# A change to a kernel

A Trainium2 kernel in raw Bass. Each change is traced through the code before it is run; then its result is given, and at the end why.

## The reference

~~~python
import numpy as np
import jax
import jax.numpy as jnp
def _softmax(x, axis=-1):
    return jax.nn.softmax(x, axis=axis)
def _gelu(x):
    return jax.nn.gelu(x, approximate=True)
def _silu(x):
    return jax.nn.silu(x)
def _sigmoid(x):
    return jax.nn.sigmoid(x)
def _layernorm(x, axis=-1, eps=1e-05):
    m = jnp.mean(x, axis=axis, keepdims=True)
    v = jnp.var(x, axis=axis, keepdims=True)
    return (x - m) / jnp.sqrt(v + eps)
def _scatter_add(tgt, idx, src, axis=0):
    return tgt.at[idx].add(src)
def _segment_sum(src, seg, n):
    return jax.ops.segment_sum(src, seg, n)
kernel_name = 'mk_prb_d1_jaxref_r8_c9dc63'
def setup_inputs(seed: int=0):
    np.random.seed(seed)
    _w = jnp.asarray
    def _L0_attn_setup():
        import jax, jax.numpy as jnp
        import numpy as np
        HEADS = 16
        SCALE = 8.0
        EPS = 1e-12
        def _l2norm(t):
            n = jnp.sqrt(jnp.sum(t * t, axis=-1, keepdims=True))
            return t / jnp.maximum(n, EPS)
        key = jax.random.key(seed)
        k0, k1, k2, k3, k4 = jax.random.split(key, 5)
        b, n, d = (1, 512, 128)
        w_scale = 1.0 / np.sqrt(d)
        return {'x': jax.random.normal(k0, (b, n, d), dtype=jnp.float32), 'Wq': jax.random.normal(k1, (d, d), dtype=jnp.float32) * w_scale, 'Wk': jax.random.normal(k2, (d, d), dtype=jnp.float32) * w_scale, 'Wv': jax.random.normal(k3, (d, d), dtype=jnp.float32) * w_scale, 'Wo': jax.random.normal(k4, (d, d), dtype=jnp.float32) * w_scale}
    _L0_attn_in = _L0_attn_setup()
    def _L0_ffn_setup():
        import jax, jax.numpy as jnp
        import numpy as np
        B, S, H, M, E, K = (4, 256, 128, 512, 8, 2)
        key = jax.random.key(seed)
        ks = jax.random.split(key, 6)
        x = jax.random.normal(ks[0], (B, S, H), dtype=jnp.float32)
        Wr = jax.random.normal(ks[1], (E, H), dtype=jnp.float32) * (1.0 / np.sqrt(H))
        W1 = jax.random.normal(ks[2], (E, M, H), dtype=jnp.float32) * np.sqrt(2.0 / (H + M))
        b1 = jax.random.normal(ks[3], (E, M), dtype=jnp.float32) * 1e-06
        W2 = jax.random.normal(ks[4], (E, H, M), dtype=jnp.float32) * np.sqrt(2.0 / (H + M))
        b2 = jax.random.normal(ks[5], (E, H), dtype=jnp.float32) * 1e-06
        return {'x': x, 'Wr': Wr, 'W1': W1, 'b1': b1, 'W2': W2, 'b2': b2}
    _L0_ffn_in = _L0_ffn_setup()
    _d = {'L0_attn_x': _L0_attn_in['x'], 'L0_attn_Wq': _L0_attn_in['Wq'], 'L0_attn_Wk': _L0_attn_in['Wk'], 'L0_attn_Wv': _L0_attn_in['Wv'], 'L0_attn_Wo': _L0_attn_in['Wo'], 'L0_ffn_Wr': _L0_ffn_in['Wr'], 'L0_ffn_W1': _L0_ffn_in['W1'], 'L0_ffn_b1': _L0_ffn_in['b1'], 'L0_ffn_W2': _L0_ffn_in['W2'], 'L0_ffn_b2': _L0_ffn_in['b2']}
    _x0 = _d['L0_attn_x']
    _d['L0_attn_x'] = jax.random.normal(jax.random.fold_in(jax.random.key(seed), 1), (16, 512, 128), dtype=_x0.dtype)
    del _x0
    return _d
def reference(L0_attn_x, L0_attn_Wq, L0_attn_Wk, L0_attn_Wv, L0_attn_Wo, L0_ffn_Wr, L0_ffn_W1, L0_ffn_b1, L0_ffn_W2, L0_ffn_b2):
    def _L0_attn_ref(x, Wq, Wk, Wv, Wo):
        import jax, jax.numpy as jnp
        import numpy as np
        HEADS = 16
        SCALE = 8.0
        EPS = 1e-12
        def _l2norm(t):
            n = jnp.sqrt(jnp.sum(t * t, axis=-1, keepdims=True))
            return t / jnp.maximum(n, EPS)
        b, n, d = x.shape
        h = HEADS
        dh = d // h
        def proj(W):
            y = jnp.einsum('bnd,df->bnf', x, W)
            return y.reshape(b, n, h, dh).transpose(0, 2, 1, 3)
        q, k, v = (proj(Wq), proj(Wk), proj(Wv))
        q = _l2norm(q)
        k = _l2norm(k)
        sim = jnp.einsum('bhid,bhjd->bhij', q, k) * SCALE
        mask_value = -jnp.finfo(sim.dtype).max
        causal = jnp.triu(jnp.ones((n, n), dtype=bool), 1)
        sim = jnp.where(causal, mask_value, sim)
        attn = jax.nn.softmax(sim, axis=-1)
        o = jnp.einsum('bhij,bhjd->bhid', attn, v)
        o = o.transpose(0, 2, 1, 3).reshape(b, n, d)
        return jnp.einsum('bnf,fd->bnd', o, Wo)
    def _L0_ffn_ref(x, Wr, W1, b1, W2, b2):
        import jax, jax.numpy as jnp
        import numpy as np
        B, S, H, M, E, K = (4, 256, 128, 512, 8, 2)
        logits = jnp.einsum('bsh,eh->bse', x, Wr)
        probs = jax.nn.softmax(logits, axis=-1)
        top_v, top_i = jax.lax.top_k(probs, K)
        top_v = top_v / jnp.sum(top_v, axis=-1, keepdims=True)
        out = jnp.zeros_like(x)
        for e in range(E):
            w_e = jnp.sum(jnp.where(top_i == e, top_v, 0.0), axis=-1)
            h = jnp.einsum('bsh,mh->bsm', x, W1[e]) + b1[e]
            h = jax.nn.gelu(h, approximate=False)
            y = jnp.einsum('bsm,hm->bsh', h, W2[e]) + b2[e]
            out = out + y * w_e[..., None]
        return out
    x = L0_attn_x
    xn = _layernorm(x, axis=-1)
    x = x + _L0_attn_ref(xn, L0_attn_Wq, L0_attn_Wk, L0_attn_Wv, L0_attn_Wo) + _L0_ffn_ref(xn, L0_ffn_Wr, L0_ffn_W1, L0_ffn_b1, L0_ffn_W2, L0_ffn_b2)
    return x
_drawn_inputs = setup_inputs
def setup_inputs(seed=0):
    import zlib
    import numpy as np
    out = dict(_drawn_inputs(seed))
    spreads = {}
    factors = {}
    for name, (base, spread) in spreads.items():
        noise = np.random.default_rng([zlib.crc32(name.encode()), seed]).standard_normal(out[name].shape)
        drawn = base * np.exp(spread * noise) if base else spread * noise
        out[name] = jnp.asarray(drawn.astype(out[name].dtype))
    for name, factor in factors.items():
        out[name] = (out[name] * factor).astype(out[name].dtype)
    return out
~~~

## The kernel

This version passes the check below. Parts that the changes do not touch are left out, as marked.

~~~python
from contextlib import ExitStack
import concourse.bass as bass
from concourse import mybir
P = 128
ALU = mybir.AluOpType
ACT = mybir.ActivationFunctionType
AX = mybir.AxisListType
F32 = mybir.dt.float32
F16 = mybir.dt.float16
I32 = mybir.dt.int32
U16 = mybir.dt.uint16
def build(nc, x, Wq, Wk, Wv, Wo, Wr, W1, b1, W2_, b2, out):
    NB, N, D = x.shape
    E, M, _ = W1.shape
    H, DH = 16, D // 16
    TB = N // P
    T = NB * TB
    QH, NQ = 4, H // 4
    MC = M // P
    TOPK = 2
    FJ = 2
    FT = FJ * P
    FSH = FT.bit_length() - 1
    FFN_TILES = (TOPK * NB * N + E * (FT - 1)) // FT
    SLOTS = FFN_TILES * FT
    HALF = NB // 2
    EARLY = (TOPK * HALF * N - E * (FT - 1) + FT - 1) // FT
    COVER = (TOPK * HALF * N + E * (FT - 1)) // FT
    RETURN0 = COVER + 2
    BACK0 = RETURN0 + 4
    MOVES = TB * TOPK
    MORE = MOVES + 1
    SENT = MOVES + MORE * (HALF - 1)
    LEAD = 4
    SCALE, NORM_EPS, LN_EPS = 8.0, 1e-12, 1e-5
    UP = 64.0
    NQK = 2 * H
    WV0, WEND = E + 2 * D, E + 3 * D
    B1C, W2C, B2C = M, M + MC, 2 * M + MC
    WX = B2C + D
    ST = 4 * TB
    SELECT = 11
    UN = 5
    UW = 1024
    CHUNK = E * FT // P
    PARTS = [(0, 0, P, P, N - P), (0, 0, 0, 0, P), (1, 1, P, P, N - P), (3, 1, 0, 3 * P, P), (2, 4, 0, 2 * P, 2 * P)]
    KEPT = [0, 2, 1, 3, 4]
    VW = 2 * DH + 2
    with ExitStack() as ctx:
        def sb(name, shape, dt=F32):
            return ctx.enter_context(nc.sbuf_tensor(name, shape, dt))
        def sem(name):
            return ctx.enter_context(nc.semaphore(name))
        def sems(names):
            return [sem(n) for n in names.split()]
        def pair(name):
            return [sem(f"{name}{s}") for s in range(2)]
        def dram(name, shape, dt=F32):
            return nc.dram_tensor(name, shape, dt).ap()
# ... lines 60 to 63 left out
        chunks = slot_x.rearrange("(c r) d -> c (r d)", r=CHUNK)
        identf = sb("identf", [P, P])
        identh = sb("identh", [P, P], F16)
        before = sb("before", [P, P], F16)
        ones = sb("ones", [P, P], F16)
        causal = sb("causal", [P, P])
        back = sb("back", [P, E])
        consti = sb("consti", [P, E + 1], I32)
        residue = sb("residue", [P, E], F16)
        wall = sb("wall", [P, WEND])
        wo = sb("wo", [P, D])
        wexp = sb("wexp", [P, E, WX])
        b1n = sb("b1n", [E * MC, P])
        acc = sb("acc", [P, T, D])
        blank = acc[:, T - CHUNK:T, :].rearrange("p t d -> p (t d)")
        my_expert = sb("my_expert", [P, E])
        my_chunk = sb("my_chunk", [P, E])
        chunk_i = sb("chunk_i", [P, E], I32)
        last_end = sb("last_end", [P, 2, E])
        pad_at = sb("pad_at", [P, 1], I32)
        xs = sb("xs", [P, 2, 2, TB, D])
        bst = sb("bst", [P, 2, TB, 6])
        mv = sb("mv", [P, 2, TB, 2])
        std = sb("std", [P, 2, TB])
        rstd = sb("rstd", [P, 2, TB])
        xns = sb("xns", [P, 2, TB, D])
        xts = sb("xts", [P, 2, 2, N])
        logits = sb("logits", [P, T, E])
        norms = sb("norms", [P, T, NQK])
        totals = xs[:, 0, 0].rearrange("p t d -> p (t d)").bitcast(F16)[:, 0:T * E].rearrange("p (c n) -> p c n", n=P)
        prob = sb("prob", [P, 2, UN, UW])
        flat_prob = prob[:].rearrange("p a u w -> p (a u w)")
        w1n = flat_prob[:, 0:M].rearrange("p (c d) -> p c d", c=MC)
        w2n = flat_prob[:, M:2 * M]
        sq = flat_prob[:, 2 * M:2 * M + 4 * TB * 2 * D].rearrange("p (a s t c) -> p a s t c", a=2, s=2, t=TB)
        split = flat_prob[:, 6 * UW:6 * UW + 2 * TB * D].bitcast(U16)\
            .rearrange("p (s t x d) -> p s t x d", s=2, t=TB, x=2)
# ... lines 101 to 112 left out
        upto = sb("upto", [P, 4, E])
# ... lines 114 to 153 left out
        psum = ctx.enter_context(nc.psum_tensor("psum", [P, 8, 512], F32))
# ... lines 155 to 158 left out
        ps_last = [ps_out, psum[:, 5, :]]
        ps_pick = psum[:, 5, 3 * D:3 * D + FFN_TILES]
        made = sem("made")
        w_in, wv_in, acc_in, b1_in, b2_in, wn_in = sems("w_in wv_in acc_in b1_in b2_in wn_in")
        rows_out = pair("rows_out")
        xs_in, cols_out = [pair("xs_in0"), pair("xs_in1")], [pair("cols_out0"), pair("cols_out1")]
        stats, mv_ready, std_ready, rstd_ready, xn_ready, split_done = sems("stats mv_ready std_ready rstd_ready xn_ready split_done")
        tr_done, xts_ready, joint_done, sq_ready, ss_ready = sems("tr_done xts_ready joint_done sq_ready ss_ready")
        norms_ready, halves, sel, selected = sems("norms_ready halves sel selected")
        blank_made, spared, pad_ready, padded = sems("blank_made spared pad_ready padded")
        wtr_done, wt_ready, btr_done, bt_ready = sems("wtr_done wt_ready btr_done bt_ready")
        r_step, counted, totals_read, placed = sems("r_step counted totals_read placed")
        routed = sem("routed")
        residue_ready, later_ready = sems("residue_ready later_ready")
        gap_exp, = sems("gap_exp")
        pick_ready, picked, plan_ready = sems("pick_ready picked plan_ready")
        xt_in, proj_done, rn_done, qn_done, proj_evac = sems("xt_in proj_done rn_done qn_done proj_evac")
        hi_done, dup_done = sems("hi_done dup_done")
        qk_turned = [sem(f"qk_turned{t}") for t in range(TB)]
# ... lines 178 to 185 left out
        def some(count):
            return not isinstance(count, int) or count > 0
        def counted_by(eng, count):
            return count if isinstance(count, int) else eng.to_reg(count)
        def known(i, value):
            return isinstance(i, int) and i == value
        def at(i, n=1):
            return slice(i, i + n) if isinstance(i, int) else bass.ds(i, n)
        def batch_rows(t, b):
            return t.rearrange("b (t p) d -> p (b t) d", p=P)[:, at(TB * b, TB), :]
        def batch_cols(b):
            return xn_cols.rearrange("b d n -> d b n")[:, at(b), :].rearrange("d b n -> d (b n)")
        def tile_rows(t, k):
            return t.rearrange("(u p) d -> p u d", p=P)[:, at(FJ * k, FJ), :]
        def stage_a(eng, step):
            for i in range(4):
                step(i, i % 2, i // 2)
            with eng.Fori(2, NB // 4 - 1) as j:
                step(2 * j, 0, j)
                step(2 * j + 1, 1, j)
            for i in range(NB // 2 - 2, NB // 2):
                step(i, i % 2, i // 2)
        def attention(eng, body, between, each=False):
            for b in range(HALF if each else 3):
                body(b, b % 2)
            if not each:
                with eng.Fori(1, HALF // 2 - 1) as i:
                    body(2 * i + 1, 1)
                    body(2 * i + 2, 0)
                body(HALF - 1, 1)
            between()
            body(HALF, 0, second=True)
            with eng.Fori(HALF // 2, NB // 2 - 2) as i:
                body(2 * i + 1, 1, second=True)
                body(2 * i + 2, 0, second=True)
            body(NB - 3, 1, second=True)
            body(NB - 2, 0, second=True)
            body(NB - 1, 1, second=True, last=True)
        def expert_tiles(eng, step):
            for k in range(4):
                step(k, k % 2)
            with eng.Fori(2, FFN_TILES // 2 - 1) as i:
                step(2 * i, 0)
                step(2 * i + 1, 1)
            for k in range(2 * (FFN_TILES // 2 - 1), FFN_TILES):
                step(k, k % 2)
        @block.sync
        def _(sp):
            def load_x(i, par):
                for s in range(2):
                    if some(2 * i + s - 3):
                        sp.wait_ge(xn_ready, 2 * i + s - 3)
                    sp.dma_start(xs[:, par, s], batch_rows(x, 2 * i + s)).then_inc(xs_in[par][s], 16)
            def load_weights(i):
                if some(2 * i):
                    sp.wait_ge(wtr_done, 2 * i)
                w1_e = W1.rearrange("e (c m) d -> m (e c) d", m=P)[:, at(MC * i, MC), :]
                sp.dma_start(w1n, w1_e).then_inc(wn_in, 16)
                w2_e = W2_.rearrange("e d m -> d e m")[:, at(i), :].rearrange("d e m -> d (e m)")
                sp.dma_start(w2n, w2_e).then_inc(wn_in, 16)
            def store(i, par):
                for s in range(2):
                    sp.wait_ge(split_done, 2 * i + s + 1)
                    sp.dma_start(batch_rows(xn_rows, 2 * i + s), split[:, s].rearrange("p t x d -> p t (x d)")).then_inc(rows_out[s], 16)
                for s in range(2):
                    sp.wait_ge(xts_ready, 2 * i + s + 1)
                    sp.dma_start(batch_cols(2 * i + s), xts[:, par, s]).then_inc(cols_out[par][s], 16)
            def step(i, par, j):
                if not known(i, 0):
                    store(i - 1, 1 - par)
                load_weights(i)
                if not (known(i, NB // 2 - 2) or known(i, NB // 2 - 1)):
                    load_x(i + 2, par)
# ... lines 259 to 265 left out
            def load_xt(b):
                if some(TB * b):
                    sp.wait_ge(proj_done, TB * b)
                sp.dma_start(xt[:], batch_cols(b)).then_inc(xt_in, 16)
            sp.wait_ge(cols_out[0][0], 16 * (NB // 4))
            load_xt(0)
            store(NB // 2 - 1, 1)
            sp.dma_start(b1n[:], b1.rearrange("e (c m) -> (e c) m", m=P)).then_inc(b1_in, 16)
            b2_all = b2.rearrange("e d -> (e d)").rearrange("(a e d) -> a e d", a=1, e=E).broadcast_to([P, E, D])
            sp.dma_start(wexp[:, :, B2C:WX], b2_all).then_inc(b2_in, 16)
            for k in range(2 * QH):
                r = 32 * (k % QH) + 2 * DH * (k // QH)
                sp.dma_start(wo[r:r + 2 * DH, :], Wo[2 * DH * k:2 * DH * (k + 1), :]).then_inc(wo_in, 16)
            sp.wait_ge(blank_made, 2)
            spare = slot_x[TOPK * T * P:SLOTS, :].rearrange("(p r) d -> p (r d)", p=P)
            sp.dma_start(spare, blank.bitcast(U16)[:, 0:2 * D * (SLOTS // P - TOPK * T)]).then_inc(spared, 16)
            for s in range(2):
                for par in range(2):
                    sp.wait_ge(cols_out[par][s], 16 * (NB // 4))
                sp.wait_ge(rows_out[s], 16 * (NB // 2))
            def load_rows(m, j):
                if some(8 * MOVES * (m - j)):
                    sp.wait_ge(moved[j], 8 * MOVES * (m - j))
                sp.dma_start(halves_of_rows[:, j, 0], batch_rows(xn_rows, m)).then_inc(rows_in[j], 16)
            sp.wait_ge(norms_ready, NB)
# ... lines 291 to 293 left out
            def turn_qk(b, t, par):
                tiles, units = counted_by(sp, TB * b + t + 1), counted_by(sp, UN * NQ * (b - 1))
                sp.wait_ge(made, 1)
                sp.wait_ge(dup_done, tiles)
                if some(b - 1):
                    sp.wait_ge(scored, units)
                sp.wait_ge(made, 1)
                to = qks[:, par].rearrange("p s q n -> p (s q) n")[:, :, t * P:(t + 1) * P]
                sp.dma_start_transpose(to, dup[:, t].rearrange("p s h c -> p (s h c)")).then_inc(qk_turned[t], 16)
            for t in range(TB):
                turn_qk(0, t, 0)
            def load_acc(first, tiles):
                acc_rows = x.rearrange("b (t p) d -> p (b t) d", p=P)
                sp.dma_start(acc[:, first:first + tiles, :], acc_rows[:, first:first + tiles, :]).then_inc(acc_in, 16)
            load_acc(0, T // 2)
            def store_out(m):
                sp.wait_ge(added, m + 1)
                sp.dma_start(batch_rows(out, m), acc[:, at(TB * m, TB), :]).then_inc(stored, 16)
            rows_at = {(1, 1): 2, (2, 1): 3, (3, 1): 4, (4, 1): 5, (5, 0): 6, (5, 3): 7, (6, 3): 8, (7, 3): 9}
            def rows_due(b, t):
                if (b, t) in rows_at:
                    load_rows(rows_at[b, t], rows_at[b, t] % 2)
            def load_tile(k, s):
                if some(k - 1):
                    sp.wait_ge(xgt_ready, k - 1)
                sp.dma_start_transpose(xg[:, s], slot_x[FT * k:FT * (k + 1), :] if isinstance(k, int)
                                       else slot_x[bass.ds(FT * k, FT), :]).then_inc(xg_in[s], 16)
            def first_tiles():
                for j in range(2):
                    sp.wait_ge(moved[j], 8 * MOVES * HALF)
                for k in range(2):
                    load_tile(k, k)
            def body(b, par, second=False, last=False):
# ... lines 327 to 337 left out
                else:
                    if not known(b, HALF):
                        count = counted_by(sp, MOVES * (b - 1))
                        sp.wait_ge(made, 1)
                        sp.wait_ge(combined, count)
                        store_out(b - HALF - 1)
                        store_out(b - 2)
            def store_tile(k, s):
                sp.wait_ge(ys_ready, k + 1)
                sp.dma_start(tile_rows(slot_y, k), ys[:, s]).then_inc(y_out[s], 16)
# ... lines 348 to 376 left out
            for h in range(2):
                sp.wait_ge(added, NB + h)
                first = TB * (NB - 1) + TB // 2 * h
                half = batch_rows(out, NB - 1)[:, TB // 2 * h:TB // 2 * (h + 1), :]
                sp.dma_start(half, acc[:, first:first + TB // 2, :]).then_inc(stored, 16)
            sp.wait_ge(stored, 16 * (NB + 1))
        @block.gpsimd
        def _(pool):
# ... lines 385 to 394 left out
            pool.memset(weight[:], 1.0)
            pool.memset(ones[:], 1.0).then_inc(made, 1)
            pool.wait_ge(made, 1)
            for m in (identf, identh):
                pool.affine_select(out=m[:], in_=m[:], compare_op=ALU.is_equal, fill=0.0, base=0,
                                   pattern=[[-1, P]], channel_multiplier=1)
            pool.affine_select(out=before[:], in_=before[:], compare_op=ALU.is_gt, fill=0.0, base=0,
                               pattern=[[1, P]], channel_multiplier=-1)
            pool.affine_select(out=causal[:], in_=causal[:], compare_op=ALU.is_ge, fill=0.0, base=0,
                               pattern=[[1, P]], channel_multiplier=-1).then_inc(made, 1)
            pool.affine_select(out=my_expert[:], in_=my_expert[:], compare_op=ALU.is_ge, fill=0.0, base=0,
                               pattern=[[-P // E, E]], channel_multiplier=1).then_inc(blank_made, 1)
            pool.tensor_copy(my_chunk[:], chunk_i[:])
            pool.tensor_copy(back[:], consti[:, 0:E])
            pool.tensor_copy(tile_at[:], consti[:, E:])
            pool.memset(weight[:, E - 1:E], 1.0 - E)
            pool.memset(weight[:, 2 * E - 1:2 * E], 1.0 - E)
            pool.memset(weight[:, 3 * E - 1:3 * E], 0.0)
            pool.memset(v[:, :, :, DH:DH + 1], 1.0)
            pool.wait_ge(blank_made, 1)
            pool.affine_select(out=my_expert[:], in_=my_expert[:], compare_op=ALU.is_gt, fill=0.0, base=P // E,
                               pattern=[[P // E, E]], channel_multiplier=-1)
            pool.memset(cnt[:], 0.0).then_inc(made, 1)
            pool.memset(blank, 0.0).then_inc(blank_made, 1)
            pool.wait_ge(residue_ready, 2)
            pool.wait_ge(xn_ready, 2)
            for c in range(T * E // P):
                same = residue[:].rearrange("p (a e) -> p a e", a=1).broadcast_to([P, T, E])
                ins = pool.affine_select(out=later[:, c], in_=same, compare_op=ALU.is_gt, fill=0.0, base=-P * c,
                                         pattern=[[E, T], [1, E]], channel_multiplier=-1)
            ins.then_inc(later_ready, 1)
            def sum_squares(i, par):
                if not (known(i, NB // 2 - 2) or known(i, NB // 2 - 1)):
                    count = counted_by(pool, 2 * i + 6)
                    pool.wait_ge(xn_ready, count)
                for s in range(2):
                    b = 2 * i + s
                    src = sq[:, par, s].rearrange("p t (h d) -> p t h d", d=DH)
                    count = counted_by(pool, TB * (b + 1))
                    pool.wait_ge(made, 1)
                    pool.wait_ge(sq_ready, count)
                    if some(b):
                        count = counted_by(pool, b)
                        pool.wait_ge(ss_ready, count)
                    pool.tensor_tensor(half_sums, src[:, :, :, 0:4], src[:, :, :, 4:8], ALU.add).then_inc(halves, 1)
                    pool.wait_ge(halves, 2 * b + 1)
                    pool.tensor_tensor(quarter_sums, half_sums[:, :, :, 0:2], half_sums[:, :, :, 2:4], ALU.add)\
                        .then_inc(halves, 1)
                    pool.wait_ge(halves, 2 * b + 2)
                    if some(b - 1):
                        pool.wait_ge(norms_ready, b - 1)
                    pool.tensor_tensor(sums[:, s], quarter_sums[:, :, :, 0], quarter_sums[:, :, :, 1], ALU.add)\
                        .then_inc(ss_ready, 1)
            def step(i, par, j):
                if not known(i, 0):
                    sum_squares(i - 1, 1 - par)
            stage_a(pool, step)
            sum_squares(NB // 2 - 1, 1)
            def pad_last_tiles():
                pool.wait_ge(pad_ready, 1)
                pool.wait_ge(spared, 16)
                pool.indirect_dma_start(chunks, bass.IndirectOffsetOnAxis(ap=pad_at[:], axis=0), blank.bitcast(U16), None)\
                    .then_inc(padded, 16)
            def move(m, j, o, back, early=False):
                if o == 0:
                    before_it = 8 * MOVES * ((NB + m if back else m) - j)
                    if some(before_it):
                        pool.wait_ge(moved[j], before_it)
                    if back:
                        pool.tensor_copy(idx[:, j], slots[:, at(TB * m, TB), :]).then_inc(idx_ready, 1)
                        count = counted_by(pool, m + 1)
                        pool.wait_ge(made, 1)
                        pool.wait_ge(idx_ready, count)
                        count = counted_by(pool, MOVES * (m - 1))
                        pool.wait_ge(made, 1)
                        if some(count):
                            pool.wait_ge(combined, count)
                    else:
                        pool.wait_ge(rows_in[j], 8 * (m - j) + 16)
                t, c = o // TOPK, o % TOPK
                done = slot_y[0:COVER * FT, :] if early else slot_y
                where = bass.IndirectOffsetOnAxis(ap=idx[:, j, t, c:c + 1] if back else slots[:, TB * m + t, c:c + 1], axis=0)
                if back:
                    pool.indirect_dma_start(rows[:, j, c, t, :], None, done, where).then_inc(moved[j], 16)
                else:
                    pool.indirect_dma_start(slot_x, where, halves_of_rows[:, j, 0, t, :], None).then_inc(moved[j], 16)
            def exps_done(count):
                count = counted_by(pool, count)
                pool.wait_ge(made, 1)
                pool.wait_ge(exp_done, count)
            def mask_inner(n, w, u):
                exps_done(UN * n + u + 1)
                p = prob[:, w % 2, KEPT[u], :].rearrange("p (r a c) -> p r a c", r=2, c=P)[:, :, 0:2]
                pool.affine_select(out=p, in_=p, compare_op=ALU.is_ge, fill=0.0, base=0,
                                   pattern=[[0, 2], [0, 2], [1, P]], channel_multiplier=-1).then_inc(masked, 1)
            def mask_first(n, w):
                exps_done(UN * n + 3)
                p = prob[:, w % 2, 0:2, :].rearrange("p u (r c) -> p (u r) c", r=2)[:, :, 0:P]
                pool.affine_select(out=p, in_=p, compare_op=ALU.is_ge, fill=0.0, base=0,
                                   pattern=[[0, QH], [1, P]], channel_multiplier=-1).then_inc(masked, 1)
            def send(b, w, place):
                turn_of = [(w, place) for w in range(NQ) for place in ((0, 1, 2) if w == NQ - 1 else (0, 2))]
                if (w, place) in turn_of:
                    piece = MOVES + MORE * (b - 1) + turn_of.index((w, place))
                    move(piece // MOVES, piece // MOVES % 2, piece % MOVES, False)
            def body(b, par, second=False, last=False):
# ... lines 501 to 503 left out
                for w in range(NQ):
                    n = NQ * b + w
                    for half in range(2):
# ... lines 507 to 516 left out
                        if known(b, 0) and slot == 3:
                            pool.wait_ge(routed, 1)
                            pool.wait_ge(padded, 16)
                        if not second and not known(b, 0):
                            send(b, w, 0 if half == 0 else 2)
# ... lines 522 to 529 left out
            def at_tile(k, phase):
                if phase == 0:
                    if some(k - 1):
                        count = counted_by(pool, k - 1)
                        pool.wait_ge(made, 1)
                        pool.wait_ge(y_done, count)
                elif phase == 3:
                    count = counted_by(pool, MC * (k + 1))
                    pool.wait_ge(made, 1)
                    pool.wait_ge(gelu_done, count)
                else:
                    count = counted_by(pool, 2 * k + phase)
                    pool.wait_ge(made, 1)
                    pool.wait_ge(hid_done, count)
            def paced(m, j, k, back):
                if back:
                    beats = ((0, 0), (0, 2), (1, 0), (1, 1), (2, 0), (2, 1), (2, 3), (3, 1)) if j == 0 else \
                        ((0, 2), (1, 0), (1, 2), (1, 3), (2, 1), (2, 3), (3, 0), (3, 2))
                else:
                    beats = (0, 0), (0, 1), (0, 3), (1, 0), (1, 2), (1, 3), (2, 1), (2, 2)
                for o in range(MOVES):
                    tile, phase = beats[o]
                    if some(k + tile + 1):
                        at_tile(k + tile, phase)
                    move(m, j, o, back, early=back)
# ... lines 555 to 563 left out
                    pool.wait_ge(y_out[s], 16 * ((COVER + 1 - s) // 2))
                for j in range(2):
                    paced(j, j, RETURN0 + 3 * j, True)
                with pool.Fori(1, HALF // 2) as i:
                    for j in range(2):
                        paced(2 * i + j, j, 7 * i + 3 * j + RETURN0, True)
            attention(pool, body, between, each=True)
        @block.scalar
        def _(act):
            def deviation(i):
                for s in range(2):
                    act.wait_ge(mv_ready, 2 * i + s + 1)
                    act.activation(std[:, s], mv[:, s, :, 1], ACT.Sqrt).then_inc(std_ready, 1)
            def part_rows(i, s):
                act.wait_ge(xn_ready, 2 * i + s + 1)
                if some(16 * i):
                    act.wait_ge(rows_out[s], 16 * i)
                act.copy(split[:, s], whole[:, s]).then_inc(split_done, 1)
            def squares(i, par, s):
                for t in range(TB):
                    tile = TB * (2 * i + s) + t
                    if t == 0 and some(2 * i + s - 3):
                        act.wait_ge(ss_ready, 2 * i + s - 3)
                    act.wait_ge(joint_done, tile + 1)
                    act.activation(sq[:, par, s, t, :], psum[:, 2 + t, E:WV0], ACT.Square)
                    act.copy(logits[:, at(tile), :], psum[:, 2 + t, 0:E].rearrange("p (a e) -> p a e", a=1))\
                        .then_inc(sq_ready, 1)
            def roots(i):
                for s in range(2):
                    act.wait_ge(ss_ready, 2 * i + s + 1)
                    act.activation(norms[:, at(TB * (2 * i + s), TB), :], sums[:, s], ACT.Sqrt, scale=1.0 / UP ** 2)\
                        .then_inc(norms_ready, 1)
            def step(i, par, j):
                for s in range(2):
                    act.wait_ge(tr_done, 2 * i + s + 1)
                    if some(16 * j):
                        act.wait_ge(cols_out[par][s], 16 * j)
                        act.wait_ge(joint_done, TB * (2 * i + s - 3))
                    act.copy(xts[:, par, s], psum[:, s, :]).then_inc(xts_ready, 1)
                part_rows(i, 0)
                if not (known(i, 0) or known(i, 1) or known(i, 2)):
# ... lines 605 to 612 left out
                for k in range(2):
                    act.wait_ge(wtr_done, 2 * i + k + 1)
                    w = wexp[:, at(i), k * W2C:k * W2C + M]
                    act.copy(w, psum[:, 6 + k, :].rearrange("p (a m) -> p a m", a=1)).then_inc(wt_ready, 1)
            deviation(0)
            stage_a(act, step)
# ... lines 619 to 622 left out
            def body(b, par, second=False, last=False):
                for q in range(NQ):
                    n = NQ * b + q
                    for u in range(UN):
                        act.wait_ge(scored, UN * n + u + 1)
                        if u == 0:
                            if some(n - 1):
                                act.wait_ge(pv_done, n - 1)
                        act.activation(prob[:, q % 2, KEPT[u], :], score[(q + u) % 2], ACT.Exp,
                                       scale=SCALE / UP ** 2).then_inc(exp_done, 1)
            def gelus(k, s):
                for c in range(MC):
                    if c % 2 == 0:
                        act.wait_ge(hid_done, 2 * k + c // 2 + 1)
                    if c == 0:
                        if some(k - 1):
                            act.wait_ge(y_done, k - 1)
                    act.activation(hs[:, s, c, :], psum[:, 2 * s + c // 2, (c % 2) * FT:(c % 2 + 1) * FT],
                                   ACT.Gelu, bias=ws[:, s, B1C + c:B1C + c + 1]).then_inc(gelu_done, 1)
            def between():
                act.wait_ge(selected, T // ST)
                act.activation(gapx[:, 0, :], gap[:], ACT.Exp).then_inc(gap_exp, 1)
                expert_tiles(act, gelus)
            attention(act, body, between)
# ... lines 647 to 649 left out
            def joint(i, par):
                for s in range(2):
                    pe.wait_ge(xts_ready, 2 * i + s + 1)
                    for t in range(TB):
                        tile = TB * (2 * i + s) + t
                        if some(tile - TB + 1):
                            pe.wait_ge(sq_ready, tile - TB + 1)
                        pe.matmul(psum[:, 2 + t, 0:WV0], xts[:, par, s, t * P:(t + 1) * P], wall[:, 0:WV0],
                                  start=True, stop=True).then_inc(joint_done, 1)
# ... lines 659 to 680 left out
            def project(b, t):
                tile = TB * b + t
                if t == 0:
                    pe.wait_ge(xt_in, 16 * (b + 1))
                if not known(b, 0):
                    if t == 1 and some(b - 2):
                        pe.wait_ge(added, b - 2)
                    pe.wait_ge(proj_evac, (tile, tile - 2, tile, tile - 2)[t])
                bank = psum[:, t, :] if known(b, 0) else ps_proj[t]
                pe.matmul(bank[:, 0:3 * D], xt[:, t * P:(t + 1) * P], wall[:, E:WEND],
                          start=True, stop=True).then_inc(proj_done, 1)
# ... lines 692 to 738 left out
            def out_project(b, projected):
                pe.wait_ge(ot_ready, b + 1)
                pe.wait_ge(proj_evac, projected)
                for t in range(TB):
                    mm = pe.matmul(ps_out[:, t * D:(t + 1) * D], ot[:, t * P:(t + 1) * P], wo[:],
                                   start=True, stop=True)
                mm.then_inc(outp_done, 1)
# ... lines 746 to 823 left out
                def hidden(k, s):
                    pe.wait_ge(xgt_ready, k + 1)
                    pe.wait_ge(w1_ready, k + 1)
                    if some(MC * (k - 1)):
                        pe.wait_ge(gelu_done, MC * (k - 1))
                    for c in range(MC):
                        mm = pe.matmul(psum[:, 2 * s + c // 2, (c % 2) * FT:(c % 2 + 1) * FT],
                                       ws[:, s, c * P:(c + 1) * P], xgt[:, s, :], start=True, stop=True)
                        if c % 2:
                            mm.then_inc(hid_done, 1)
# ... lines 834 to 848 left out
                def step(k, s):
                    hidden(k, s)
                    if not known(k, 0):
                        outputs(k - 1, 1 - s)
# ... lines 853 to 864 left out
        def _(dve):
            back_t = back[:].rearrange("p (a e) -> p a e", a=1).broadcast_to([P, ST, E])
            def by_expert(ap):
                return ap.rearrange("p (t a) -> p t a", a=1).broadcast_to([P, ST, E])
            def select(h, c):
                tiles = at(ST * h, ST)
                src = spent[:] if c else logits[:, tiles, :]
                k = SELECT * h + 6 * c
                if c == 0:
                    count = counted_by(dve, ST * (h + 1))
                    dve.wait_ge(made, 1)
                    dve.wait_ge(sq_ready, count)
                    if some(h):
                        dve.wait_ge(selected, h)
                else:
                    dve.wait_ge(sel, k)
                dve.tensor_reduce(top[:, c], src, AX.X, ALU.max).then_inc(sel, 1)
                dve.wait_ge(sel, k + 1)
                dve.tensor_tensor(mark[:], src, by_expert(top[:, c]), ALU.is_equal).then_inc(sel, 1)
                dve.wait_ge(sel, k + 2)
                dve.tensor_tensor(mark[:], mark[:], back_t, ALU.mult).then_inc(sel, 1)
                dve.wait_ge(sel, k + 3)
                dve.tensor_reduce(rank[:, c], mark[:], AX.X, ALU.max).then_inc(sel, 1)
                dve.wait_ge(sel, k + 4)
                dve.tensor_tensor(hot[:, c, tiles, :], mark[:], by_expert(rank[:, c]), ALU.is_equal).then_inc(sel, 1)
                dve.wait_ge(sel, k + 5)
                if c == 0:
                    dve.scalar_tensor_tensor(out=spent[:], in0=hot[:, 0, tiles, :], scalar=-3.0e38, in1=src,
                                             op0=ALU.mult, op1=ALU.add).then_inc(sel, 1)
                else:
                    dve.tensor_tensor(both[:, tiles, :], hot[:, 0, tiles, :], hot[:, 1, tiles, :], ALU.add)
                    dve.tensor_tensor(gap[:, tiles], top[:, 1], top[:, 0], ALU.subtract).then_inc(selected, 1)
            def statistics(i, par, j):
                for s in range(2):
                    dve.wait_ge(xs_in[par][s], 16 * (j + 1))
                    if some(2 * i + s - 1):
                        dve.wait_ge(mv_ready, 2 * i + s - 1)
                    for t in range(TB):
                        ins = dve.bn_stats(bst[:, s, t, :], xs[:, par, s, t, :])
                    ins.then_inc(stats, 1)
                for s in range(2):
                    count = counted_by(dve, 2 * i + s + 1)
                    dve.wait_ge(made, 1)
                    dve.wait_ge(stats, count)
                    if some(2 * i + s - 1):
                        dve.wait_ge(xn_ready, 2 * i + s - 1)
                    for t in range(TB):
                        ins = dve.bn_aggr(mv[:, s, t, :], bst[:, s, t, :])
                    ins.then_inc(r_step, 1)
                for s in range(2):
                    dve.wait_ge(r_step, 2 * i + 2)
                    if some(2 * i + s - 1):
                        dve.wait_ge(std_ready, 2 * i + s - 1)
                    dve.tensor_scalar(mv[:, s, :, 1], mv[:, s, :, 1], LN_EPS, None, ALU.add).then_inc(mv_ready, 1)
            def normalise(i, par):
                for s in range(2):
# ... lines 921 to 930 left out
                        ins = dve.tensor_scalar(xns[:, s, t, :], xs[:, par, s, t, :], mv[:, s, t, 0:1],
                                                rstd[:, s, t:t + 1], ALU.subtract, ALU.mult)
                    ins.then_inc(xn_ready, 1)
            def step(i, par, j):
                normalise(i, par)
                if not known(i, NB // 2 - 1):
                    statistics(i + 1, 1 - par, j + par)
                if known(i, 3):
                    dve.wait_ge(made, 3)
                if par == 1 and not known(i, 1):
                    select(j - 1, 0)
                if par == 0 and not (known(i, 0) or known(i, 2)):
                    select(j - 2, 1)
            statistics(0, 0, 0)
            dve.wait_ge(made, 2)
            dve.tensor_reduce(mark[:, 0, :], identf[:].rearrange("p (j e) -> p e j", e=E), AX.X, ALU.add)\
                .then_inc(residue_ready, 1)
            dve.wait_ge(residue_ready, 1)
            dve.tensor_copy(residue[:], mark[:, 0, :]).then_inc(residue_ready, 1)
            stage_a(dve, step)
            steps = NB
            def next_step():
                nonlocal steps
                steps += 1
                return steps
            def scale_of(b):
                if some(TB * b):
                    dve.wait_ge(qn_done, TB * b)
                dve.tensor_scalar(rnb[:], norms[:, at(TB * b, TB), :], NORM_EPS / UP, None, ALU.max)\
                    .then_inc(rn_done, 1)
                dve.wait_ge(rn_done, 2 * b + 1)
                dve.reciprocal(rnb[:], rnb[:]).then_inc(rn_done, 1)
            def prepare(b, par, t):
                tile = TB * b + t
                if t == 0:
                    dve.wait_ge(rn_done, 2 * b + 2)
                dve.wait_ge(proj_done, tile + 1)
                if some(tile):
                    dve.wait_ge(dup_done, tile)
                if some(b):
                    dve.wait_ge(qk_turned[t], 16 * b)
                bank = psum[:, t, :] if known(b, 0) else ps_proj[t]
                scale = rnb[:, t, :].rearrange("p (h a) -> p h a", a=1).broadcast_to([P, NQK, DH])
                dve.tensor_tensor(qn[:], bank[:, 0:2 * D].rearrange("p (h d) -> p h d", d=DH), scale, ALU.mult)\
                    .then_inc(qn_done, 1)
                dve.wait_ge(qn_done, tile + 1)
                q_to = dup[:, t, 0].rearrange("p h (a b d) -> p h a b d", a=2, b=2)
                k_to = dup[:, t, 1].rearrange("p h (a b d) -> p h a b d", a=2, b=2)
                def twice(ap):
                    return ap.rearrange("p h (a d) -> p h a d", a=1).broadcast_to([P, H, 2, DH])
                q32, k32 = twice(qn[:, 0:H, :]), twice(qn[:, H:NQK, :])
                dve.tensor_copy(q_to[:, :, :, 0, :], q32)
                dve.tensor_copy(k_to[:, :, 0, :, :], k32).then_inc(hi_done, 1)
                dve.wait_ge(hi_done, tile + 1)
                dve.tensor_tensor(q_to[:, :, :, 1, :], q32, q_to[:, :, :, 0, :], ALU.subtract)
                dve.tensor_tensor(k_to[:, :, 1, :, :], k32, k_to[:, :, 0, :, :], ALU.subtract).then_inc(dup_done, 1)
                if t == 0 and some(NQ * (b - 1)):
                    dve.wait_ge(pv_done, NQ * (b - 1))
                dve.tensor_copy(v[:, par, t * H:(t + 1) * H, 0:DH], bank[:, 2 * D:3 * D].rearrange("p (h d) -> p h d", d=DH))\
                    .then_inc(proj_evac, 1)
            select(T // ST - 2, 1)
            dve.wait_ge(norms_ready, 1)
            scale_of(0)
            prepare(0, 0, 0)
            prepare(0, 0, 1)
            for c in range(TOPK):
                select(T // ST - 1, c)
            dve.wait_ge(btr_done, 1)
            dve.tensor_copy(wexp[:, :, B1C:W2C], psum[:, 6, 0:E * MC].rearrange("p (e c) -> p e c", e=E))\
                .then_inc(bt_ready, 1)
# ... lines 1001 to 1005 left out
            def stepped(ins):
                ins.then_inc(r_step, 1)
                dve.wait_ge(r_step, next_step())
# ... lines 1009 to 1036 left out
            with nc.allow_low_precision(reason="one number that isn't zero, and whole"):
                dve.tensor_reduce(pad_at[:], last_end[:, 0], AX.X, ALU.add).then_inc(pad_ready, 1)
            dve.wait_ge(placed, 1)
            dve.wait_ge(norms_ready, NB)
            ranks = ps_pc.rearrange("p (h t e) -> p h t e", h=2, e=E)
            ahead = logits[:].rearrange("p (h t) e -> p h t e", h=2)
            at_rank = place.rearrange("p (h t) e -> p h t e", h=2)
            def of_halves(ap):
                return ap.rearrange("p h (a e) -> p h a e", a=1).broadcast_to([P, 2, T // 2, E])
            dve.tensor_tensor(ahead, ranks, of_halves(upto[:, 1:3]), ALU.is_ge)
# ... lines 1047 to 1058 left out
            def pick_tiles():
                stepped(dve.tensor_scalar(past[:], ends[:].rearrange("p c e -> p (c e)"), tile_at[:], None, ALU.is_le))
                stepped(dve.tensor_tensor(past[:], past[:], weight[:], ALU.mult))
                stepped(dve.tensor_reduce(expert[:], past[:], AX.X, ALU.add))
                dve.tensor_scalar(pick[:], ones[:], expert[:], None, ALU.mult).then_inc(pick_ready, 1)
            def write_plan():
                dve.wait_ge(picked, 1)
                dve.tensor_copy(tile_i[:], ps_pick).then_inc(plan_ready, 1)
            def mask2(n, q):
                dve.wait_ge(exp_done, UN * (n + 1))
                p = prob[:, q % 2, QH, :].rearrange("p (g c) -> p g c", g=QH)[:, :, 0:P]
                dve.tensor_tensor(p, p, causal[:].rearrange("p (a c) -> p a c", a=1).broadcast_to([P, QH, P]), ALU.mult)\
                    .then_inc(masked2, 1)
# ... lines 1072 to 1088 left out
            def turn_divided(b):
                dve.wait_ge(norm_done, 2 * b + 2)
                if some(b):
                    dve.wait_ge(outp_done, b)
                dve.transpose(ot, divided).then_inc(ot_ready, 1)
            def add_attention(b, combines):
                dve.wait_ge(outp_done, b + 1)
                if some(combines):
                    dve.wait_ge(combined, combines)
                if known(b, 0):
                    dve.wait_ge(acc_in, 16)
                a = acc[:, at(TB * b, TB), :]
                dve.tensor_tensor(a, ps_out.rearrange("p (t d) -> p t d", t=TB), a, ALU.add).then_inc(added, 1)
# ... lines 1102 to 1157 left out
                def copy_w1(k, s):
                    e = dve.value_load(tile_i[0:1, at(k)], min_val=0, max_val=E - 1)
                    if some(k - 1):
                        dve.wait_ge(hid_done, 2 * (k - 1))
                        dve.wait_ge(gelu_done, MC * (k - 1))
                    dve.tensor_copy(ws[:, s:s + 1, 0:W2C], wexp[:, at(e), 0:W2C]).then_inc(w1_ready, 1)
                    return e
                def copy_w2(k, s, e):
                    if some(k - 1):
                        dve.wait_ge(y_done, k - 1)
                        dve.wait_ge(ys_ready, k - 1)
                    dve.tensor_copy(ws[:, s:s + 1, W2C:WX], wexp[:, at(e), W2C:WX]).then_inc(w2_ready, 1)
                def copy_x(k, s):
                    landed = counted_by(dve, 8 * (k - s) + 16)
                    dve.wait_ge(made, 1)
                    dve.wait_ge(xg_in[s], landed)
                    if some(2 * (k - 1)):
                        dve.wait_ge(hid_done, 2 * (k - 1))
                    dve.tensor_copy(xgt_halves[:, s], xg[:, s]).then_inc(xgt_ready, 1)
                def copy_y(k, s):
                    dve.wait_ge(y_done, k + 1)
                    if some(8 * (k - s)):
                        dve.wait_ge(y_out[s], 8 * (k - s))
                    bias = ws[:, s:s + 1, B2C:WX].broadcast_to([P, FJ, D])
                    dve.tensor_tensor(ys[:, s], psum[:, 6 + s, 0:FT].rearrange("p (j d) -> p j d", j=FJ), bias, ALU.add)\
                        .then_inc(ys_ready, 1)
                def share_gates():
                    dve.wait_ge(gap_exp, 1)
                    dve.tensor_scalar(gapx[:, 1], gapx[:, 0], 1.0, None, ALU.add).then_inc(r_step, 1)
                    dve.wait_ge(r_step, next_step())
                    dve.reciprocal(gate[:, 0], gapx[:, 1]).then_inc(r_step, 1)
                    dve.wait_ge(r_step, next_step())
                    dve.tensor_tensor(gate[:, 1], gate[:, 0], gapx[:, 0], ALU.mult).then_inc(r_step, 1)
                    dve.wait_ge(r_step, next_step())
# ... lines 1192 to 1195 left out
                def step(k, s):
                    more = not isinstance(k, int) or k + 1 < FFN_TILES
                    if more:
                        e = copy_w1(k + 1, 1 - s)
                        copy_x(k + 1, 1 - s)
                    if not known(k, 0):
                        copy_y(k - 1, 1 - s)
                    if more:
                        copy_w2(k + 1, 1 - s, e)
# ... lines 1205 to 1249 left out
            def add_half(h):
                dve.wait_ge(outp_done, NB + h)
                if h == 0:
                    dve.wait_ge(combined, MOVES * NB)
                first = TB * (NB - 1) + TB // 2 * h
                a = acc[:, first:first + TB // 2, :]
                whole = ps_last[h].rearrange("p (t d) -> p t d", t=TB)
                dve.tensor_tensor(a, whole[:, TB // 2 * h:TB // 2 * (h + 1), :], a, ALU.add).then_inc(added, 1)
# ... lines 1258 to 1262 left out
_INS = ["L0_attn_x", "L0_attn_Wq", "L0_attn_Wk", "L0_attn_Wv", "L0_attn_Wo", "L0_ffn_Wr", "L0_ffn_W1", "L0_ffn_b1",
        "L0_ffn_W2", "L0_ffn_b2"]
def kernel(**inputs):
# ... lines 1266 to 1270 left out
    for name in _INS:
        a = _np.ascontiguousarray(inputs[name])
        arrays[f"in_{name}"] = a
        args.append(nc.dram_tensor(f"in_{name}", a.shape, mybir.dt.from_np(a.dtype), kind="ExternalInput").ap())
    shape = arrays["in_L0_attn_x"].shape
    args.append(nc.dram_tensor("out_0", shape, F32, kind="ExternalOutput").ap())
# ... lines 1277 to 1280 left out
~~~

## The check

Each version is built for the chip and then run in the instruction-level simulator with its race detector on. The run must end, and the outputs must be finite and agree with the reference within bounds. A version can fail by a data race, a semaphore race, a deadlock, NaN or inf, wrong values, a read of memory that it has not written, or a refusal by the build. The simulator fills memory that was never written with NaN and refuses most reads of bytes that still belong to an earlier tile.

## Change 1, to the kernel above

~~~diff
--- before.py
+++ after.py
@@ -38,7 +38,7 @@
     WV0, WEND = E + 2 * D, E + 3 * D
     B1C, W2C, B2C = M, M + MC, 2 * M + MC
     WX = B2C + D
-    ST = 4 * TB
+    ST = T // 2
     SELECT = 11
     UN = 5
     UW = 1024
@@ -165,7 +165,7 @@
         stats, mv_ready, std_ready, rstd_ready, xn_ready, split_done = sems("stats mv_ready std_ready rstd_ready xn_ready split_done")
         tr_done, xts_ready, joint_done, sq_ready, ss_ready = sems("tr_done xts_ready joint_done sq_ready ss_ready")
         norms_ready, halves, sel, selected = sems("norms_ready halves sel selected")
-        blank_made, spared, pad_ready, padded = sems("blank_made spared pad_ready padded")
+        sieved, blank_made, spared, pad_ready, padded = sems("sieved blank_made spared pad_ready padded")
         wtr_done, wt_ready, btr_done, bt_ready = sems("wtr_done wt_ready btr_done bt_ready")
         r_step, counted, totals_read, placed = sems("r_step counted totals_read placed")
         routed = sem("routed")
@@ -276,7 +276,7 @@
             for k in range(2 * QH):
                 r = 32 * (k % QH) + 2 * DH * (k // QH)
                 sp.dma_start(wo[r:r + 2 * DH, :], Wo[2 * DH * k:2 * DH * (k + 1), :]).then_inc(wo_in, 16)
-            sp.wait_ge(blank_made, 2)
+            sp.wait_ge(blank_made, 1)
             spare = slot_x[TOPK * T * P:SLOTS, :].rearrange("(p r) d -> p (r d)", p=P)
             sp.dma_start(spare, blank.bitcast(U16)[:, 0:2 * D * (SLOTS // P - TOPK * T)]).then_inc(spared, 16)
             for s in range(2):
@@ -403,7 +403,7 @@
             pool.affine_select(out=causal[:], in_=causal[:], compare_op=ALU.is_ge, fill=0.0, base=0,
                                pattern=[[1, P]], channel_multiplier=-1).then_inc(made, 1)
             pool.affine_select(out=my_expert[:], in_=my_expert[:], compare_op=ALU.is_ge, fill=0.0, base=0,
-                               pattern=[[-P // E, E]], channel_multiplier=1).then_inc(blank_made, 1)
+                               pattern=[[-P // E, E]], channel_multiplier=1).then_inc(sieved, 1)
             pool.tensor_copy(my_chunk[:], chunk_i[:])
             pool.tensor_copy(back[:], consti[:, 0:E])
             pool.tensor_copy(tile_at[:], consti[:, E:])
@@ -411,11 +411,10 @@
             pool.memset(weight[:, 2 * E - 1:2 * E], 1.0 - E)
             pool.memset(weight[:, 3 * E - 1:3 * E], 0.0)
             pool.memset(v[:, :, :, DH:DH + 1], 1.0)
-            pool.wait_ge(blank_made, 1)
+            pool.wait_ge(sieved, 1)
             pool.affine_select(out=my_expert[:], in_=my_expert[:], compare_op=ALU.is_gt, fill=0.0, base=P // E,
                                pattern=[[P // E, E]], channel_multiplier=-1)
             pool.memset(cnt[:], 0.0).then_inc(made, 1)
-            pool.memset(blank, 0.0).then_inc(blank_made, 1)
             pool.wait_ge(residue_ready, 2)
             pool.wait_ge(xn_ready, 2)
             for c in range(T * E // P):
@@ -570,6 +569,8 @@
             attention(pool, body, between, each=True)
         @block.scalar
         def _(act):
+            act.wait_ge(made, 1)
+            act.copy(blank, upto[:, 0, 0:1].broadcast_to([P, CHUNK * D])).then_inc(blank_made, 1)
             def deviation(i):
                 for s in range(2):
                     act.wait_ge(mv_ready, 2 * i + s + 1)
@@ -937,10 +938,8 @@
                     statistics(i + 1, 1 - par, j + par)
                 if known(i, 3):
                     dve.wait_ge(made, 3)
-                if par == 1 and not known(i, 1):
-                    select(j - 1, 0)
-                if par == 0 and not (known(i, 0) or known(i, 2)):
-                    select(j - 2, 1)
+                if known(i, NB // 2 - 2):
+                    select(0, 0)
             statistics(0, 0, 0)
             dve.wait_ge(made, 2)
             dve.tensor_reduce(mark[:, 0, :], identf[:].rearrange("p (j e) -> p e j", e=E), AX.X, ALU.add)\
@@ -988,7 +987,7 @@
                     dve.wait_ge(pv_done, NQ * (b - 1))
                 dve.tensor_copy(v[:, par, t * H:(t + 1) * H, 0:DH], bank[:, 2 * D:3 * D].rearrange("p (h d) -> p h d", d=DH))\
                     .then_inc(proj_evac, 1)
-            select(T // ST - 2, 1)
+            select(0, 1)
             dve.wait_ge(norms_ready, 1)
             scale_of(0)
             prepare(0, 0, 0)
~~~

### Trace

1. Hunks in order.
- `ST = 4 * TB` becomes `T // 2`: 16 becomes 32, which touches `by_expert`, `back_t`, `select`, and `T // ST`.
- Semaphore `sieved` is added.
- SP's wait on `blank_made` drops from 2 to 1, before the `spare` store.
- Pool's first `my_expert` select now increments `sieved`.
- Pool's wait before the second `my_expert` select moves to `sieved`, and the memset of `blank` goes.
- ACT gains a wait on `made` and a copy of broadcast `upto[:, 0, 0:1]` into `blank`.
- DVE's per-step selects become one `select(0, 0)` at step `NB // 2 - 2`.
- The select after `stage_a` becomes `select(0, 1)`.

2. Constants. NB=16, N=512, D=128, E=8, so TB=4, T=64, ST=32, T // ST = 2. `select` must run for (h, c) = (0,0), (0,1), (1,0), (1,1). Tile ranges are 0..31 and 32..63, which cover `logits`, `hot`, `both` and `gap` exactly.

3. Is `select(0, 0)` called exactly once? `stage_a` runs i = 0..3 as ints, `Fori(2, 3)` gives i = 4, 5, then come 6 and 7. `known(i, 6)` needs an int equal to 6, so only the seventh step calls it. `select(0, 1)` follows `stage_a`, and `for c in range(TOPK): select(T // ST - 1, c)` gives (1,0) and (1,1). All four pairs run once, in order.

4. `sel` values. For (0,0), k=0: reduce 1, equality 2, multiply 3, rank reduce 4, `hot` 5, `spent` 6. For (0,1), k = 6: it waits `sel` 6 and its five instructions reach 11, then `selected` becomes 1. For (1,0), k = 11 = SELECT * 1: it waits `selected` 1, and increments reach 17. (1,1) has k = 17, ends at 22, and `selected` is 2. The waits k+1..k+5 match every increment, and ACT's `act.wait_ge(selected, T // ST)` asks for 2, which is reached.

5. Can the wait on `sq_ready` stall DVE for ever? (0,0) at step 6 wants 32, i.e. batches 0..7, pairs 0..3. The former schedule ran `select(j - 1, 0)` at i=5, j=2, which is h=1 with 16-tile groups, also 32. So 32 was demanded one step earlier than now, and `squares` for pairs 0..3 cannot depend on DVE work after that point. The former i=7 select wanted 48; nothing now wants that inside the stage. (1,0) wants 64, the same value at the same place as the former h=3. No cycle arises from the printed waits.

6. Reuse of `mark`, `spent`, `top`. `mark[:, 0, :]` first feeds `residue`; the copy increments `residue_ready` before `stage_a`. The first later write of `mark` is the equality in (0,0), which waits `sel` 1 from a reduce queued behind that copy. The ScalarE/VectorE queues are strict FIFO by the Trainium skill's PSUM page, but its VectorE page says that does not make a read after write safe. Here it is a write after a read with a semaphore-waited instruction between them. `spent` is written at `sel` 6 and (0,1) waits 6 before reading. (1,0) overwrites `top[:, 0]`, last read by the `gap` subtraction, which increments `selected`; (1,0) waits for 1. Closed.

7. Shapes. `mark[:]` and `spent[:]` against `hot[:, c, tiles, :]` need 32 by 8; `by_expert(top[:, c])` needs `top` [P, 2, 32]. Their declarations lie in omitted lines; the printed uses are consistent only if they are sized by ST. Growth is about 512 bytes each for `mark` and `spent` and 256 for `top` and `rank` together, so the space sum is skipped. Whether omitted code (`between`, the counting matmuls) waits on `selected` with a literal is not visible and is not guessed at.

8. The `made` waits. `known(i, 3)` still waits `made` 3, given by the `cnt` memset that stays. Increments are `ones` 1, `causal` 2, `cnt` 3. The removed memset of `blank` incremented only `blank_made`, so no `made` wait loses its setter.

9. `blank_made` and `sieved`. Increments of `blank_made`: ACT's copy alone, total 1. The printed wait is SP's, for 1. `sieved`: one increment from the first `my_expert` select, one wait for 1 before the second, which works in place on the same bytes. Neither wait can be met by a different increment.

10. The ACT copy. `blank` is `acc[:, 48:64, :]` as [P, 2048], CHUNK = 8 * 256 / 128 = 16. The source is [P, 1] with step 0, count 2048, both fp32 in SBUF, legal for ScalarE to read and write. Values must be exactly zero since `blank.bitcast(U16)` pads slots. Destination count equals source count.

11. Who writes `upto[:, 0, 0:1]` before it? `act.wait_ge(made, 1)` covers Pool work up to `pool.memset(ones[:], 1.0)`. The GPSIMD page warns that consecutive Pool instructions are no barrier between cores; but each core does its share in order and the semaphore fires once all eight are complete, so earlier Pool memsets are complete too. The printed lines show no writer of `upto[:, 0]`. The ten omitted Pool lines directly before hold the start-up fills (`identf`, `my_expert`, `consti` have their first writes there as well). The printed reader `upto[:, 1:3]` looks like a prefix whose entry 0 is a zero base. This is compatible with a zero fill there but not shown. It remains the main risk, as a read of unwritten bytes.

12. Readers of `blank`. SP's spare store takes 2 * 128 * 14 = 3584 of 4096 U16 columns, after `blank_made` 1. Pool's `pad_last_tiles` waits `spared` 16, whose DMA was issued after SP's wait, so the copy is ordered before Pool's read transitively, even though Pool no longer writes it. Does another write of these bytes race? `load_acc(0, T // 2)` writes tiles 0..31, and comes later on SP; tiles 48..63 are loaded in omitted lines, after the padding if as before, and that path saw the same SP and Pool order.

13. Does the ACT copy stall anything? Its only wait is `made` 1, from Pool's start-up, which has no printed wait ahead of it on ACT. `deviation(0)` then follows. SP reaches its `blank_made` wait after the stage. No cycle.

14. Weighing. Select counts, semaphores and readers of `blank` all close. The riskiest new access is the read of `upto[:, 0, 0:1]`; `act.wait_ge(made, 1)` closes its order, while the zero fill itself lies in omitted lines. The forecast is a pass, with an unwritten read or a hidden literal on `selected` as the residual.

Verdict before the run: it passes the check (chance of passing: 79 in 100).

### Result

The version passed the check.

## Why change 1 passed

A near version produced NaN or inf:

~~~text
NonfiniteError: xs has 37 nan elements, 0.1129150390625%
~~~

From that version to this one:

~~~diff
--- before.py
+++ after.py
@@ -76,4 +76,5 @@
         b1n = sb("b1n", [E * MC, P])
         acc = sb("acc", [P, T, D])
+        blank = acc[:, T - CHUNK:T, :].rearrange("p t d -> p (t d)")
         my_expert = sb("my_expert", [P, E])
         my_chunk = sb("my_chunk", [P, E])
@@ -88,5 +89,4 @@
         xns = sb("xns", [P, 2, TB, D])
         xts = sb("xts", [P, 2, 2, N])
-        filler = xts[:].rearrange("p a s n -> p (a s n)").bitcast(U16)
         logits = sb("logits", [P, T, E])
         norms = sb("norms", [P, T, NQK])
@@ -166,5 +166,5 @@
         tr_done, xts_ready, joint_done, sq_ready, ss_ready = sems("tr_done xts_ready joint_done sq_ready ss_ready")
         norms_ready, halves, sel, selected = sems("norms_ready halves sel selected")
-        sieved, spared, pad_ready, padded = sems("sieved spared pad_ready padded")
+        sieved, blank_made, spared, pad_ready, padded = sems("sieved blank_made spared pad_ready padded")
         wtr_done, wt_ready, btr_done, bt_ready = sems("wtr_done wt_ready btr_done bt_ready")
         r_step, counted, totals_read, placed = sems("r_step counted totals_read placed")
@@ -277,7 +277,7 @@
                 r = 32 * (k % QH) + 2 * DH * (k // QH)
                 sp.dma_start(wo[r:r + 2 * DH, :], Wo[2 * DH * k:2 * DH * (k + 1), :]).then_inc(wo_in, 16)
-            sp.wait_ge(xts_ready, NB)
+            sp.wait_ge(blank_made, 1)
             spare = slot_x[TOPK * T * P:SLOTS, :].rearrange("(p r) d -> p (r d)", p=P)
-            sp.dma_start(spare, filler[:, 0:2 * D * (SLOTS // P - TOPK * T)]).then_inc(spared, 16)
+            sp.dma_start(spare, blank.bitcast(U16)[:, 0:2 * D * (SLOTS // P - TOPK * T)]).then_inc(spared, 16)
             for s in range(2):
                 for par in range(2):
@@ -451,8 +451,7 @@
             sum_squares(NB // 2 - 1, 1)
             def pad_last_tiles():
-                pool.wait_ge(xts_ready, NB)
                 pool.wait_ge(pad_ready, 1)
                 pool.wait_ge(spared, 16)
-                pool.indirect_dma_start(chunks, bass.IndirectOffsetOnAxis(ap=pad_at[:], axis=0), filler, None)\
+                pool.indirect_dma_start(chunks, bass.IndirectOffsetOnAxis(ap=pad_at[:], axis=0), blank.bitcast(U16), None)\
                     .then_inc(padded, 16)
             def move(m, j, o, back, early=False):
@@ -571,4 +570,6 @@
         @block.scalar
         def _(act):
+            act.wait_ge(made, 1)
+            act.copy(blank, upto[:, 0, 0:1].broadcast_to([P, CHUNK * D])).then_inc(blank_made, 1)
             def deviation(i):
                 for s in range(2):
~~~

The delicate place is what fills the unused rows of `slot_x`. `split` and `halves_of_rows` handle each row as two runs of D 16-bit halves, which are rejoined into fp32 later (the rejoining is partly in left-out lines). This rule comes from the code: filler bits must stay finite after that regrouping.

The near version wrote `filler`, the fp32 bytes of `xts` bitcast to U16. There low and high halves alternate. Position d meets position d + 128, of the same parity, so half of the pairs put a low mantissa half where the exponent belongs. About one in 256 of those is NaN.

The message fits: 37 is 0.1129150390625% of 32768, the 128 by 256 elements of one `xgt[:, s]`, whereas the kernel's own `xs` has 262144. The message's `xs` is likely that operand of `hidden`.

`act.copy(blank, upto[:, 0, 0:1].broadcast_to([P, CHUNK * D]))` gives each partition one repeated value. If that value is zero, as the name suggests, every regrouping is zero. The order holds through `blank_made` 1 on SP, then `spared` 16 on Pool.

In the near version a padding row reaches only its own hidden column, and real tokens gather their own slots. On a chip the matmuls of `hidden` would still read the NaNs, but the rows of `slot_y` that they spoil would likely never be gathered; not run.

The trace in hindsight. The forecast was right. Steps 10 to 12 decided it: legal copy, source written before, and readers ordered by `blank_made` and `spared`.

Step 10 is false where it says "Values must be exactly zero": the bits only have to rejoin into finite numbers that also stay finite in the matmuls that read them. A constant 1.0, bits 0x3F800000, would rejoin into 0 and about 1.002. The step also never named the half-by-half regrouping, which is the real danger.

Step 11 rested on left-out lines and a guess about `upto`. The pass settles that those bytes were written and harmless, though not that they are zero. It also settles the sizes doubted in step 7 and any left-out wait on `selected`, as far as the simulator shows. The counts in steps 2 to 5 hold when recounted.

To carry over. When a change swaps the source of padding bytes that are bitcast and later regrouped into another dtype, check that the regrouped bits are finite, as well as that the source was written and its readers are ordered.
